# A change to a kernel

A Trainium2 kernel in raw Bass. Each change is traced through the code before it is run; then its result is given, and at the end why.

## The inputs

From the reference program:

~~~python
kernel_name = 'mk_xattn_ffn_d4_seqx_r8_7de162'
~~~

The reference program's inputs, by name, type and shape:

~~~text
x: float32 [16, 64, 256]
ctx_2048: float32 [16, 64, 256]
L0_xattn_w: float32 [256]
L0_xattn_u: float32 [256]
L0_ffn_W_gate: float32 [16, 256]
L0_ffn_W_qkv: float32 [768, 256]
L1_xattn_wq: float32 [256, 256]
L1_xattn_bq: float32 [256]
L1_xattn_wkv: float32 [512, 256]
L1_xattn_bkv: float32 [512]
L1_xattn_wp: float32 [256, 256]
L1_xattn_bp: float32 [256]
L1_ffn_input2: float32 [256, 256]
L1_ffn_scale: float32 []
L1_ffn_scale1: float32 []
L2_ffn_w_gate_up: float32 [2048, 256]
L2_ffn_w_proj: float32 [256, 1024]
L3_ffn_gate_w: float32 [8, 256]
L3_ffn_w1: float32 [8, 896, 256]
L3_ffn_w2: float32 [8, 256, 896]
L3_ffn_w3: float32 [8, 896, 256]
~~~

## The kernel

This version passes the check below. Parts that the changes do not touch are left out, as marked.

~~~python
from contextlib import ExitStack
import concourse.bass as bass
from concourse import mybir
F32 = mybir.dt.float32
BF16 = mybir.dt.bfloat16
I32 = mybir.dt.int32
U32 = mybir.dt.uint32
ALU = mybir.AluOpType
ACT = mybir.ActivationFunctionType
AX = mybir.AxisListType
P = 128
B, T, D = 16, 64, 256
N = B * T
# ... lines 14 to 44 left out
def program(nc, x, ctx_2048, ctx_channels, L0_xattn_w, L0_xattn_u, L0_ffn_W_gate, L0_ffn_W_qkv, L1_xattn_wq, L1_xattn_bq,
            L1_xattn_wkv, L1_xattn_bkv, L1_xattn_wp, L1_xattn_bp, L1_ffn_input2, L1_ffn_scale, L1_ffn_scale1,
            L2_ffn_w_gate_up, L2_ffn_w_proj, L3_ffn_gate_w, L3_ffn_experts, out):
    with ExitStack() as ctx:
# ... lines 49 to 61 left out
        identb = sb("identb", [P, P], BF16)
# ... lines 63 to 90 left out
        def ps(b, lo=0, hi=512):
            return bank[b // 2][:, 512 * (b % 2) + lo:512 * (b % 2) + hi]
# ... lines 93 to 100 left out
        ucol, wcol, nucol, nwcol, bqcol, bkcol = (carve(KC) for _ in range(6))
# ... lines 102 to 124 left out
        DEC, O, G, A, E, A2, E2, EV2, PS_, QS_, EV, DEN, NUM = ([carve(N + 4) for _ in range(KC)] for _ in range(13))
# ... lines 126 to 130 left out
        KBD = [[carve(HC, P) for _ in range(KC)] for _ in range(2)]
        wide = sb("wide", [P, 22 * D])
# ... lines 133 to 140 left out
        VBD = [aside(2 * 8 * 2 * (HD + 1)).rearrange("p (a b c) -> p a b c", a=2, b=8) for _ in range(2)]
        SS = [carve(H * T) for _ in range(2)]
        PR = [carve(H * T) for _ in range(2)]
# ... lines 144 to 158 left out
        QS = [carve(TU, D, dt=BF16) for _ in range(RING)]
# ... lines 160 to 163 left out
        qrest = [carve(D) for _ in range(2)]
# ... lines 165 to 170 left out
        q2 = carve(KC, D, dt=BF16, at=f8_at + 2 * KC * D)
# ... lines 172 to 184 left out
        s_f8 = Signals("f8_")
# ... lines 186 to 208 left out
        x6 = [carve(KC, N, dt=BF16) for _ in range(3)]
        silu = carve(512)
        H6B = [carve(H6) for _ in range(2)]
        HT6 = [carve(H6) for _ in range(2)]
# ... lines 213 to 217 left out
        PR7 = [carve(4, D) for _ in range(2)]
        VT7 = [carve(4, T) for _ in range(2)]
# ... lines 220 to 222 left out
        XT8 = wide[:, 0:KC * N].rearrange("p (c t) -> p c t", c=KC)
# ... lines 224 to 236 left out
        before = small(P // 2).bitcast(BF16)
# ... lines 238 to 333 left out
        def pool_attention(e, ch, s):
            def kbd(i):
                if NT * s + i >= 2:
                    e.wait_ge(s_att["scores_made"], NT * s + i - 1)
                for c in range(1 if s == 0 else KC):
                    src = kTs if s == 0 else KT[:, c, P * i:P * i + P]
                    last = e.tensor_tensor(KBD[i % 2][c], src.unsqueeze(1).broadcast_to([P, HC, P]),
                                           headmask.unsqueeze(2).broadcast_to([P, HC, P]), ALU.mult)
                last.then_inc(s_att["key_blocks"], 1)
            if s == 0:
                for t in range(NT + 1):
# ... lines 345 to 347 left out
                    if t < NT:
# ... lines 349 to 351 left out
                        e.tensor_copy(krep, SEL[:, t, 0:HD].unsqueeze(1).broadcast_to([P, HC, HD])).then_inc(s_att["key_repeated"], 1)
# ... lines 353 to 372 left out
        def pe_attention(e, s, token_to_channel, turn_half, project_half):
# ... lines 374 to 411 left out
            def scores(i):
# ... lines 413 to 426 left out
                for c in range(KC):
                    if s == 0:
                        e.matmul(sbank(i)[:, 512 * c:512 * c + 512], identb[:, :], causal.rearrange("p a b -> p (a b)"),
# ... lines 430 to 580 left out
        def vec_attention(e, ch, s):
# ... lines 582 to 599 left out
            def select(i):
# ... lines 601 to 614 left out
                ind = gate[:, 2, :].unsqueeze(2).broadcast_to([P, H, HD])
# ... lines 616 to 625 left out
            def shift(i):
# ... lines 627 to 633 left out
                e.tensor_tensor(SS[i % 2].rearrange("p (h m) -> p h m", m=T), src,
                                gate[:, 6, :].unsqueeze(2).broadcast_to([P, H, T]), ALU.subtract).then_inc(s_att["scores_shifted"], 1)
# ... lines 636 to 640 left out
            def normalise(i):
                e.wait_ge(s_att["values_made"], NT * s + i + 1)
                o = ps(4 + i % 2, 0, H * (HD + 1)).rearrange("p (h d) -> p h d", d=HD + 1)
                ch.link(e.reciprocal(rec.unsqueeze(2), o[:, :, HD:HD + 1]))
                out_ = o[:, :, 0:HD]
                if s == 0:
                    dst = OA[:, i, :]
                    e.tensor_tensor(dst.rearrange("p (h d) -> p h d", d=HD), out_,
                                    rec.unsqueeze(2).broadcast_to([P, H, HD]), ALU.mult).then_inc(s_att["out_normalised"], 1)
                    e.wait_ge(s_att["out_normalised"], i + 1)
                    xi = X[:, D * i:D * i + D]
                    e.tensor_tensor(xi, xi, dst, ALU.add).then_inc(x_done, 1)
                    if i % 4:
                        tile_stats(e, 2, i - 1)
                else:
                    ch.link(e.tensor_tensor(out_, out_, rec.unsqueeze(2).broadcast_to([P, H, HD]), ALU.mult))
                    quantise_in_psum(e, ch, out_, XN[:, D * i:D * i + D], gate[:, 7, 0:4]).then_inc(s_att["out_quantised"], 1)
            L = 1 if s == 0 else 0
            for t in range(NT + 5):
                for f, lag in ((shift, 1 + L), (normalise, 3 + L), (probs_T, 2 + L)):
                    if 0 <= t - lag < NT:
                        f(t - lag)
                if s == 0 and t == 0:
                    vec_f8_weights(e, ch)
                    for c in range(2):
                        vec_ternary_sums(e, ch, c)
                if s == 0 and t < NT:
                    select(t)
                if s == 0 and t == 0:
                    for c in range(2, TW // TCH):
                        vec_ternary_sums(e, ch, c)
                if s == 0 and t == NT:
                    e.wait_ge(x_done, NT + 4)
                    norm_variance(e, ch, 2, 0, 4, first=3)
                if s == 0 and t == NT + 1:
                    quantise_norm(0, 4)
                if s == 0 and t == NT + 3:
                    e.wait_ge(x_done, 2 * NT)
                    norm_variance(e, ch, 2, 4, NT, first=NT - 1)
                if s == 1 and t == 1:
                    quantise_norm(4, NT)
        def vec_middle(e, ch):
            def stats_behind(s, i, lo):
                if i > lo:
                    tile_stats(e, s, i - 1)
            def variance(s, lo, hi):
                e.wait_ge(x_done, NT * (s - 1) + hi)
                norm_variance(e, ch, s, lo, hi, first=hi - 1)
            def add_attention(lo, hi):
                e.wait_ge(s_att["bias_added"], NT)
                for i in range(lo, hi):
                    e.wait_ge(s_att["projected"], i + 2 - i % 2)
                    xi = X[:, D * i:D * i + D]
                    e.tensor_tensor(xi, xi, ps(i // 2, D * (i % 2), D * (i % 2) + D), ALU.add).then_inc(x_done, 1)
                    stats_behind(3, i, lo)
                variance(3, lo, hi)
            def add_f8(lo, hi):
                for i in range(lo, hi):
                    e.wait_ge(s_f8["projected"], i + 2 - i % 2)
                    xi = X[:, D * i:D * i + D]
                    e.scalar_tensor_tensor(xi, ps(i // 2, D * (i % 2), D * (i % 2) + D), fsc[:, 4:5], xi,
                                           ALU.mult, ALU.add).then_inc(x_done, 1)
                    stats_behind(4, i, lo)
                variance(4, lo, hi)
            def round_half(hf):
                cols = slice(N * hf, N * hf + N)
                e.wait_ge(s_xn, 3 * NT + 4 * hf + 4)
                ch.link(e.tensor_scalar(f8a, XN[:, cols], fsc[:, 0:1], None, ALU.mult))
                ch.link(round_f8(e, ch, f8a, f8b, q1[:, cols]))
                e.sem_inc(s_f8["norm_rounded"], 1)
            add_attention(0, 4)
            norm_tiles(e, 3, 0, 4)
            round_half(0)
            add_attention(4, NT)
            add_f8(0, 4)
            norm_tiles(e, 3, 4, NT)
            norm_tiles(e, 4, 0, 4)
            split_q(e, ch, 0, qrest[0])
            round_half(1)
            split_q(e, ch, 1, qrest[0])
            add_f8(4, NT)
            norm_tiles(e, 4, 4, NT)
        def vec_f8_weights(e, ch):
            e.wait_ge(s_f8["weights_loaded"], 48)
            ch.link(e.reciprocal(fsc[:, 2:4], fsc[:, 0:2]))
            ch.link(e.tensor_tensor(fsc[:, 4:5], fsc[:, 2:3], fsc[:, 3:4], ALU.mult))
# ... lines 727 to 733 stand in the diff
                    for j in range(4):
                        i = 4 * hf + j
                        last = e.transpose(ps(4 + KC * hf + c).bitcast(BF16)[:, P * j:P * j + P],
                                           q1[:, D * i + P * c:D * i + P * c + P], identb[:, :])
                    last.then_inc(s_f8["turned_in_psum"], 1)
                e.wait_ge(s_f8["weights_rounded"], 1)
                e.wait_ge(s_f8["turned_ready"], KC * hf + KC)
                e.wait_ge(x_done, 2 * NT + 4 * hf + 4)
                for i in range(4 * hf, 4 * hf + 4):
                    for c in range(KC):
# ... lines 744 to 749 stand in the diff
                    g = KC * hf + c
                    e.wait_ge(s_f8["turned_in_psum"], g + 1)
                    e.activation(q1T[:, c, 512 * hf:512 * hf + 512], ps(4 + g).bitcast(BF16)[:, 0:512], ACT.Copy).then_inc(s_f8["turned_ready"], 1)
            act_blanks(e, KS[2:4], True)
            e.wait_ge(s_att["projected"], NT)
            act_blanks(e, QS[0:2], False)
            turned_f8(0)
            act_blanks(e, QS[2:4], True)
            e.activation(VT1[:, :, :, DH:2 * DH], ident[:, 0:1].broadcast_to([P, KC * (UNITS + 1) * DH]).rearrange(
                "p (c u k) -> p c u k", c=KC, k=DH), ACT.Copy, bias=1.0, scale=0.0)
            e.activation(VT1[:, :, UNITS, 0:DH], ident[:, 0:KC * DH].rearrange("p (c k) -> p c k", c=KC), ACT.Copy,
                         bias=1.0, scale=0.0).then_inc(s_chan["value_columns"], 1)
            e.wait_ge(s_loaded["ctxT"], 16)
            e.activation(VT1[:, :, 0:UNITS, 0:DH], CT.rearrange("p c (u k) -> p c u k", k=DH), ACT.Copy)\
                .then_inc(s_chan["value_columns"], 1)
            turned_f8(1)
        ROWS = 9 * DH
        PAIRS = UNITS // 2
        TP5 = TU // 2
        QSCALE = DH ** -0.5
        def sp_parts(e, i, dram, parts, stored):
            for j in range(dram.shape[0]):
                e.dma_start(dram[j, :, TU * i:TU * i + TU, :].rearrange("k u d -> u k d"),
                            parts[j % 3][:, D * i:D * i + D]).then_inc(stored, 16)
        def sp_context_parts(e, i):
            e.wait_ge(s_chan["ctx_split"], 1 + 2 * i // NT)
            sp_parts(e, i, c_dram, cpart, s_chan["ctx_parts_stored"])
        def sp_first_keys(e):
            e.wait_ge(s_chan["fill_ready"], 1)
            e.wait_ge(s_chan["stack_blanks"], 1)
            for r in range(RING):
                e.dma_start(KS[r][ROWS:ROWS + 3, :, :], fill5[32:35, :].rearrange("p (u d) -> p u d", d=D))\
                    .then_inc(s_chan["key_ones"], 16)
            for i in range(RING):
                sp_stack_k(e, i)
        def sp_stack_k(e, i):
            if i >= RING:
                e.wait_ge(s_chan["scores_T_made"], TP5 * (i - RING + 1))
            for r in range(3):
                e.dma_start(KS[i % RING][3 * DH * r:3 * DH * (r + 1), :, :],
                            c_dram[r:r + 3, :, TU * i:TU * i + TU, :].rearrange("j k u d -> (j k) u d"))\
                    .then_inc(s_chan[f"stacked{i % RING}"], 16)
        def sp_stack_q(e, i):
            e.wait_ge(s_chan[f"norm_parts_stored{i % RING}"], 16 * 3 * (i // RING + 1))
            src = q_dram[:, :, TU * i:TU * i + TU, :].rearrange("j k u d -> (j k) (u d)")
            for r in range(3):
                e.dma_start(QS[i % RING][3 * DH * r:3 * DH * (r + 1), :, :].rearrange("p u d -> p (u d)"), src)\
                    .then_inc(s_chan[f"stacked{i % RING}"], 16)
            if i >= RING:
                e.dma_start(QS[i % RING][ROWS:ROWS + 3, :, :], fill5[0:3, :].rearrange("p (u d) -> p u d", d=D))\
                    .then_inc(s_chan[f"stacked{i % RING}"], 16)
        def sp_channel(e):
            def store(i):
                if i < NT:
                    e.wait_ge(s_chan["norm_split"], i + 1)
                    sp_parts(e, i, q_dram, qpart, s_chan[f"norm_parts_stored{i % RING}"])
            def stack(i):
                if i < NT:
                    if i >= RING:
                        sp_stack_k(e, i)
                    elif i == 0:
                        e.wait_ge(s_chan["stack_blanks"], 2)
                    sp_stack_q(e, i)
            for i in range(RING):
                store(i)
                stack(i)
            for i in range(NT + 2):
                if i < NT:
                    maxima_in(e, i)
                if 2 <= i < SETS + 2:
                    values_in(e, i - 2)
                if i >= 1:
                    stack(i + RING - 1)
                store(i + RING)
            for i in range(SETS, NT):
                values_in(e, i)
        def maxima_in(e, i):
            e.wait_ge(s_chan["maxima_split"], i + 1)
            for j in range(3):
                e.dma_start(QS[i % RING][ROWS + j:ROWS + j + 1, :, :].rearrange("j u d -> j (u d)"),
# ... lines 830 to 862 left out
        def act_blanks(e, stacks, signal):
            for s in stacks:
                rows = s[64:P, :, :].rearrange("p u d -> p (u d)").bitcast(F32)
                last = e.activation(rows, ident[64:P, 0:1].broadcast_to([P - 64, STACK]), ACT.Copy, scale=0.0)
# ... lines 867 to 884 left out
        def pair_steps(fns):
            for w in range(PAIRS + max(lag for _, lag in fns) + 1):
# ... lines 887 to 889 left out
        def pe_channel(e):
            e.wait_ge(x_done, 3 * NT + 4)
            e.wait_ge(s_f8["turned_ready"], 2 * KC)
# ... lines 893 to 1016 left out
        def spread(ap):
            return ap.unsqueeze(2).broadcast_to([P, TCH // GROUP, GROUP])
# ... lines 1019 to 1113 left out
        def act_ternary(e, ch, turned):
            for g, (dst, _) in enumerate(t6_blocks()):
# ... lines 1116 to 1135 left out
        def pe_ternary(e, token_to_channel):
            e.wait_ge(s_chan["probs_ready"], PAIRS)
            e.wait_ge(s_chan["values_copied"], 4 * NT)
            for g, (_, blocks) in enumerate(t6_blocks()):
# ... lines 1140 to 1142 left out
                for j, b in enumerate(blocks):
                    last = e.transpose(ps(g % 4 + 4).bitcast(BF16)[:, P * j:P * j + P], b, identb[:, :])
# ... lines 1145 to 1270 left out
        def pool_experts(e, ch):
# ... lines 1272 to 1275 left out
            ch.link(e.tensor_copy(before, before_f))
# ... lines 1277 to 1305 left out
        def vec_experts(e, ch):
# ... lines 1307 to 1309 left out
            def per_tile(a):
                return a.unsqueeze(2).broadcast_to(wide_e)
            def per_expert(a):
                return a.unsqueeze(1).broadcast_to(wide_e)
# ... lines 1314 to 1347 left out
                                    r["cnt"].rearrange("p e t -> p t e"), ALU.add))
            ch.link(e.tensor_tensor(r["pos"], r["pos"], per_expert(v["base"]), ALU.add))
            for k, o in enumerate(("o1", "o2")):
                ch.link(e.tensor_tensor(r["sel"], r["pos"], r[o], ALU.mult))
                ch.link(e.tensor_reduce(posk[:, k, :], r["sel"], AX.X, ALU.add))
            ch.link(e.tensor_scalar(slot_of, posk, 1.0 / P, -(P - 1) / (2.0 * P), ALU.mult, ALU.add))
            ch.link(e.tensor_scalar(slot_of, slot_of, MAGIC, None, ALU.add))
            ch.link(e.tensor_scalar(slot_of, slot_of, MAGIC, None, ALU.subtract))
            ch.link(e.scalar_tensor_tensor(lane_of, slot_of, -float(P), posk, ALU.mult, ALU.add))
            ch.link(e.tensor_tensor(hi_hot[:, :, 0, :], slot_no.unsqueeze(1).broadcast_to([P, 2 * NT, SLOTS]),
                                    slot_of.rearrange("p k t -> p (k t)").unsqueeze(2).broadcast_to([P, 2 * NT, SLOTS]), ALU.is_equal))
            ch.link(e.tensor_tensor(hi_hot[:, :, 1, :], hi_hot[:, :, 0, :],
                                    tile_base.unsqueeze(2).broadcast_to([P, 2 * NT, SLOTS]), ALU.mult))
            ch.link(e.tensor_scalar(hi_hot[:, :, 0, :], hi_hot[:, :, 0, :], lane_1, None, ALU.mult))
            for k in range(2):
                e.tensor_tensor(lo_hot[:, NT * k:NT * k + NT, :], lane_no.unsqueeze(1).broadcast_to([P, NT, P]),
                                lane_of[:, k, :].unsqueeze(2).broadcast_to([P, NT, P]), ALU.is_equal).then_inc(s_moe["rows_marked"], 1)
            ch.link(e.tensor_tensor(cmp8, tile_no.unsqueeze(2).broadcast_to([P, SLOTS, E8]),
                                    v["end"].unsqueeze(1).broadcast_to([P, SLOTS, E8]), ALU.is_ge))
            ch.link(e.tensor_reduce(etf, cmp8, AX.X, ALU.add))
            ch.link(e.tensor_scalar(etf, etf, E8 - 1.0, float(ESIZE), ALU.min, ALU.mult))
            e.tensor_copy(etab[:, :], etf).then_inc(s_moe["tile_experts"], 1)
            e.wait_ge(s_moe["rows_summed"], 1)
            ch.link(e.tensor_copy(spare, ps(3, SLOTS, 2 * SLOTS)))
            ch.link(e.scalar_tensor_tensor(source, ps(3, 0, SLOTS), -1.0, spare, ALU.add, ALU.add))
            ch.link(e.scalar_tensor_tensor(spare, source, 0.0, spare_row, ALU.is_lt, ALU.mult))
            ch.link(e.tensor_tensor(source, source, spare, ALU.add))
            ch.link(e.tensor_copy(to_row[:, :], source))
            e.tensor_scalar(from_row[:, :], to_row[:, :], N - 1, None, ALU.bitwise_and).then_inc(s_moe["rows_known"], 1)
            def hidden(s, par):
                if later(s, 2):
                    e.wait_ge(s_moe["hidden_turned"], s - 1)
                for hf in range(2):
                    cols = slice(I8 // 2 * hf, I8 // 2 * (hf + 1))
                    e.wait_ge(s_moe["silu_ready"], 2 * s + hf + 1)
                    e.tensor_tensor(HB8[par][:, cols], silu8[:, cols], bank[hf][:, 512:512 + I8 // 2], ALU.mult)\
                        .then_inc(s_moe["hidden_ready"], 1)
            def hidden_T(s, par):
                e.wait_ge(s_moe["hidden_turned"], s + 1)
                if later(s, 2):
                    e.wait_ge(s_moe["down_made"], s - 1)
                e.tensor_copy(HT8[par][:, 512:I8], bank[2][:, 512:I8]).then_inc(s_moe["hidden_T_vector"], 1)
            def result(s, par):
                e.wait_ge(s_moe["down_made"], s + 1)
                if later(s, 2):
                    e.wait_ge(s_moe[f"results_stored{par}"], 8 * (s - par))
                e.tensor_copy(yb[par], ps(7, 0, D)).then_inc(s_moe["results_ready"], 1)
            slot_steps(e, [(hidden_T, 2), (result, 3), (hidden, 1)])
            for i in range(NT):
                e.wait_ge(s_moe[f"results_in{i // 2}"], 32)
                xi = X[:, D * i:D * i + D]
                ch.link(e.scalar_tensor_tensor(xi, YG[:, 0, i, :], weight8[:, 0, i:i + 1], xi, ALU.mult, ALU.add))
                e.scalar_tensor_tensor(xi, YG[:, 1, i, :], weight8[:, 1, i:i + 1], xi, ALU.mult, ALU.add).then_inc(x_done, 1)
        def act_experts(e, turned):
            turned(XT8, 0, "moe")
            e.wait_ge(s_moe["logits_shifted"], 1)
            e.activation(route["ex"], route["lg"], ACT.Exp).then_inc(s_moe["logits_exp"], 1)
            e.wait_ge(s_xn, 8 * NT)
            e.dma_start(xn_dram.rearrange("(t p) d -> p t d", p=P), XN[:, :].rearrange("p (t d) -> p t d", d=D))\
                .then_inc(s_moe["norm_stored"], 16)
            e.wait_ge(s_moe["tile_experts"], 1)
            e.wait_ge(s_moe["rows_known"], 1)
            def rows_T(s, par):
                e.wait_ge(s_moe["rows_turned"], s + 1)
                if later(s, 2):
                    e.wait_ge(s_moe["gate_up_made"], 2 * s - 2)
                e.activation(xbT[par], ps(6, 0, D), ACT.Copy).then_inc(s_moe["rows_T_ready"], 1)
            def gate_silu(s, par):
                for hf in range(2):
                    e.wait_ge(s_moe["gate_up_made"], 2 * s + hf + 1)
                    if later(s, 1):
                        e.wait_ge(s_moe["hidden_ready"], 2 * s + hf - 1)
                    e.activation(silu8[:, I8 // 2 * hf:I8 // 2 * (hf + 1)], bank[hf][:, 0:I8 // 2], ACT.Silu)\
                        .then_inc(s_moe["silu_ready"], 1)
            def hidden_T(s, par):
                e.wait_ge(s_moe["hidden_turned"], s + 1)
                if later(s, 2):
                    e.wait_ge(s_moe["down_made"], s - 1)
                e.activation(HT8[par][:, 0:512], bank[2][:, 0:512], ACT.Copy).then_inc(s_moe["hidden_T_scalar"], 1)
            slot_steps(e, [(rows_T, 0), (hidden_T, 2), (gate_silu, 1)])
# ... lines 1428 to 1433 stand in the diff
            for i in range(NT):
                for c in range(KC):
# ... lines 1436 to 1449 stand in the diff
                e.wait_ge(s_moe[f"rows_in{par}"], 8 * (s - par) + 16)
                if later(s, 1):
                    e.wait_ge(s_moe["rows_T_ready"], s)
                for c in range(KC):
                    last = e.transpose(ps(6, P * c, P * c + P), xb[par][:, P * c:P * c + P], ident[:, :])
                last.then_inc(s_moe["rows_turned"], 1)
            def expert(s):
                return e.value_load(etab[0:1, bass.ds(s, 1)], min_val=0, max_val=(E8 - 1) * ESIZE)
            def gate_up(s, par):
                off = expert(s)
                e.wait_ge(s_moe["rows_T_ready"], s + 1)
                hw = I8 // 2
                for hf in range(2):
                    if later(s, 1):
                        e.wait_ge(s_moe["hidden_ready"], 2 * s + hf - 1)
                    for c in range(KC):
                        for gu in range(2):
                            last = e.matmul(bank[hf][:, 512 * gu:512 * gu + hw], xbT[par][:, P * c:P * c + P],
                                            region[:, bass.ds(off + (2 * gu + c) * I8 + hw * hf, hw)],
                                            start=(c == 0), stop=(c == KC - 1))
                    last.then_inc(s_moe["gate_up_made"], 1)
            def hidden_T(s, par):
                e.wait_ge(s_moe["hidden_ready"], 2 * s + 2)
                if later(s, 1):
                    e.wait_ge(s_moe["hidden_T_scalar"], s)
                    e.wait_ge(s_moe["hidden_T_vector"], s)
                for k in range(I8 // P):
                    last = e.transpose(bank[2][:, P * k:P * k + P], HB8[par][:, P * k:P * k + P], ident[:, :])
                last.then_inc(s_moe["hidden_turned"], 1)
            def down(s, par):
                off = expert(s)
                e.wait_ge(s_moe["hidden_T_scalar"], s + 1)
                e.wait_ge(s_moe["hidden_T_vector"], s + 1)
                if later(s, 1):
                    e.wait_ge(s_moe["results_ready"], s)
                for k in range(I8 // P):
                    last = e.matmul(ps(7, 0, D), HT8[par][:, P * k:P * k + P],
                                    region[:, bass.ds(off + 4 * I8 + D * k, D)], start=(k == 0), stop=(k == I8 // P - 1))
                last.then_inc(s_moe["down_made"], 1)
            slot_steps(e, [(rows_T, 0), (down, 3), (hidden_T, 2), (gate_up, 1)])
        block = ctx.enter_context(nc.Block())
        def tiles_in(e, hf, dst, src, what):
            e.dma_start(dst[:, 4 * D * hf:4 * D * hf + 4 * D].rearrange("p (t d) -> p t d", d=D),
                        src[8 * hf:8 * hf + 8].rearrange("(t b) s d -> (b s) t d", b=2)).then_inc(s_loaded[what], 16)
        def wkv_cols(c, hf, lead=0):
            return slice(512 * hf + lead, 512 * hf + 512 + lead)
        UNITS_WKV = [(c, hf) for hf in range(2) for c in range(KC)]
        @block.sync
        def _(e):
            for hf in range(2):
                tiles_in(e, hf, X[:, :], x, f"x{hf}")
            e.dma_start(wq_raw, L1_xattn_wq.rearrange("(r p) d -> p r d", p=P)).then_inc(s_loaded["wqp"], 16)
            e.dma_start(wp_raw, L1_xattn_wp.rearrange("(r p) d -> p r d", p=P)).then_inc(s_loaded["wqp"], 16)
            e.dma_start(CT, ctx_channels).then_inc(s_loaded["ctxT"], 16)
            for dst, src in ((bqcol, L1_xattn_bq), (bkcol, L1_xattn_bkv[0:D])):
                e.dma_start(dst, src.rearrange("(c p) -> p c", p=P), allow_slow_non_contiguous=True).then_inc(s_loaded["wkv"], 16)
            for dst, src in ((bvrow, L1_xattn_bkv[D:2 * D]), (bprow, L1_xattn_bp)):
                e.dma_start(dst, src.partition_broadcast(P)).then_inc(s_loaded["wkv"], 16)
            e.dma_start(C.rearrange("p (t d) -> p t d", d=D),
                        ctx_2048.rearrange("(t b) s d -> (b s) t d", b=2)).then_inc(s_loaded["ctx"], 16)
            e.dma_start(wqkvT, L0_ffn_W_qkv).then_inc(s_loaded["wqkv"], 16)
            e.dma_start(wgT, L0_ffn_W_gate).then_inc(s_loaded["wqkv"], 16)
            e.dma_start(wkvT, L1_xattn_wkv).then_inc(s_loaded["wkv"], 16)
            e.wait_ge(x_done, NT)
            e.dma_start(q2_raw, L1_ffn_input2.rearrange("(c p) d -> p c d", p=P)).then_inc(s_f8["weights_loaded"], 16)
            e.dma_start(fsc[:, 0:1], L1_ffn_scale.unsqueeze(0).partition_broadcast(P)).then_inc(s_f8["weights_loaded"], 16)
            e.dma_start(fsc[:, 1:2], L1_ffn_scale1.unsqueeze(0).partition_broadcast(P)).then_inc(s_f8["weights_loaded"], 16)
            for c in range(TW // TCH):
                sp_ternary_load(e, c)
            for i in range(NT):
                sp_context_parts(e, i)
            sp_first_keys(e)
            sp_channel(e)
            sp_experts(e)
            for j in (0, 2):
                results_in(e, j)
            out_tiles = out.rearrange("(t b) s d -> t (b s) d", b=2)
            for i in range(NT):
                e.wait_ge(x_done, NT * (STAGES - 1) + i + 1)
                e.dma_start(out_tiles[i], X[:, D * i:D * i + D]).then_inc(s_out, 16)
            e.wait_ge(s_out, 16 * NT)
        @block.gpsimd
        def _(e):
# ... lines 1533 to 1537 left out
            e.tensor_copy(identb[:, :], ident[:, :]).then_inc(s_ident, 1)
# ... lines 1539 to 1549 left out
            ch.link(e.tensor_copy(causal, causal_f.unsqueeze(1).broadcast_to([P, HC, T])))
# ... lines 1551 to 1580 left out
        def _(e):
# ... lines 1582 to 1613 left out
            for g, (_, srcs) in enumerate(blocks):
# ... lines 1615 to 1639 left out
        def _(e):
# ... lines 1641 to 1658 left out
            for c in range(KC):
                ch.link(e.activation(DEC[c][:, 0:N], ident[:, 0:1].broadcast_to([P, N]), ACT.Identity, bias=wcol[:, c:c + 1], scale=0.0))
# ... lines 1661 to 1689 left out
        def _(e):
# ... lines 1691 to 1786 left out
~~~

## The check

Each version is built for the chip and then run in the instruction-level simulator with its race detector on. The run must end, and the outputs must be finite and agree with the reference within bounds. A version can fail by a data race, a semaphore race, a deadlock, NaN or inf, wrong values, a read of memory that it has not written, or a refusal by the build. The simulator fills memory that was never written with NaN and refuses most reads of bytes that still belong to an earlier tile.

## Change 1, to the kernel above

~~~diff
--- before.py
+++ after.py
@@ -727,7 +727,12 @@
             w = q2_raw.rearrange("p a b -> p (a b)")
             ch.link(e.tensor_scalar(w, w, fsc[:, 1:2], None, ALU.mult))
             round_f8(e, ch, w, q2_tmp, q2.rearrange("p a b -> p (a b)")).then_inc(s_f8["weights_rounded"], 1)
+        def pe_warm(e, b, n):
+            for _ in range(n):
+                e.matmul(ps(b), identb[:, :], q2.rearrange("p a b -> p (a b)"), start=True, stop=True)
         def pe_f8(e):
+            e.wait_ge(s_f8["weights_rounded"], 1)
+            pe_warm(e, 6, 12)
             for hf in range(2):
                 e.wait_ge(s_f8["norm_rounded"], hf + 1)
                 for c in range(KC):
@@ -744,6 +749,7 @@
                         last = e.matmul(ps(i // 2, D * (i % 2), D * (i % 2) + D), q1T[:, c, P * i:P * i + P], q2[:, c, :],
                                         start=(c == 0), stop=(c == KC - 1))
                     last.then_inc(s_f8["projected"], 1)
+                pe_warm(e, 4, (36, 6)[hf])
         def act_f8(e):
             def turned_f8(hf):
                 for c in range(KC):
@@ -1428,6 +1434,9 @@
             for j in (1, 3):
                 results_in(e, j)
         def pe_experts(e, token_to_channel):
+            def pe_idle(n):
+                for _ in range(n):
+                    e.matmul(ps(4), before, XT8[:, 0, 0:256].bitcast(BF16), start=True, stop=True)
             token_to_channel(XN, 0, s_xn, 7 * NT)
             e.wait_ge(s_turned, TURN["moe"] + 4)
             e.wait_ge(s_moe["router_loaded"], 16)
@@ -1436,14 +1445,17 @@
                     last = e.matmul(ps(5, E8 * i, E8 * i + E8), XT8[:, c, P * i:P * i + P], gwT[:, c, :], start=(c == 0),
                                     stop=(c == KC - 1))
             last.then_inc(s_moe["logits_in_psum"], 1)
+            pe_idle(10)
             e.wait_ge(s_moe["choices_made"], 1)
             e.matmul(ps(6, 0, 64), before, cnt_b, start=True, stop=True)
             e.matmul(ps(6, 64, 128), onesb, cnt_b, start=True, stop=True).then_inc(s_moe["ranks_made"], 1)
+            pe_idle(18)
             for j in range(2 * NT):
                 e.wait_ge(s_moe["rows_marked"], 1 + j // NT)
                 last = e.matmul(ps(3, 0, 2 * SLOTS), lo_hot[:, j, :], hi_hot[:, j, :, :].rearrange("p v s -> p (v s)"),
                                 start=(j == 0), stop=(j == 2 * NT - 1))
             last.then_inc(s_moe["rows_summed"], 1)
+            pe_idle(14)
             e.wait_ge(s_moe["tile_experts"], 1)
             e.wait_ge(s_moe["experts_loaded"], 16 * E8)
             def rows_T(s, par):
~~~

### Trace

1. Hunk by hunk.
   - Hunk 1 adds `pe_warm`: bf16 matmuls with `identb` stationary and `q2` (KC*D = 512 columns) moving, into `ps(b)`. `pe_f8` gains a wait on `s_f8["weights_rounded"]` and 12 matmuls into `ps(6)`.
   - Hunk 2 adds 36, then 6, matmuls into `ps(4)` after each half's `projected` increments.
   - Hunk 3 defines `pe_idle`: `before` stationary, `XT8[:, 0, 0:256].bitcast(BF16)` moving, into `ps(4)`.
   - Hunk 4 calls it 10, 18 and 14 times. No semaphore is incremented by any new line.

2. Are the operands of `pe_warm` legal? `q2 = carve(KC, D, dt=BF16, ...)` flattens to 512 columns. The output `ps(b)` is 512 fp32, one 2 KiB bank. Both operands are bf16. The shape fits.

3. Is `q2` written before the 12 matmuls? `round_f8(... q2 ...).then_inc(s_f8["weights_rounded"], 1)` is the writer, and the new wait is for 1. `vec_f8_weights` is called at s == 0, t == 0 and depends on three weight DMAs (48), so no later PE result is needed. The wait neither hangs nor leaves `q2` unwritten.

4. Can `ps(6)` still be read by another engine at the 12 matmuls? In `pe_f8` it is next used at hf = 1, c = 0 (4+2+0 = 6), after these on the same queue. Its earlier readers in attention are in lines left out, so their ordering cannot be established here.

5. `ps(4)` after hf = 0: the transpose for g = 0 was copied out by ACT with `then_inc(s_f8["turned_ready"], 1)`, and PE waited for KC*0+KC = 2. Both banks 4 and 5 are drained. At hf = 1 the transposes use 6 and 7, and PE waits for 4. Six further matmuls into bank 4 therefore meet no ACT read. Projections use `ps(i // 2)`, banks 0 to 3. The results are overwritten by later `start=True` groups, as the Trainium skill's PSUM page describes for a first matmul.

6. Could `q2` be overwritten during the last six reads, which follow `projected` = 8? It is a carved region, and the later carves' offsets are left out; no printed line overwrites it there.

7. `pe_idle` in shape: 256 fp32 words reinterpreted as bf16 give 512 columns, and `before` is `small(P // 2).bitcast(BF16)`, 128 columns. The output fits `ps(4)`. The router needs all turned halves, `s_turned` at `TURN["moe"] + 4`, so XT8 is written before the read. `ps(5, E8 * i, ...)` holds logits in another bank, and `ps(6)` and `ps(3)` hold counts and row sums; none is bank 4.

8. Who writes `before`? `pool_experts` has `ch.link(e.tensor_copy(before, before_f))`. The old first read stood after `e.wait_ge(s_moe["choices_made"], 1)`. The new first call stands ahead of it, after only `s_turned`, the waits in `token_to_channel(XN, 0, s_xn, 7 * NT)` and `router_loaded`. None of the printed waits names this copy. Whether Pool's earlier work orders it through `s_xn` is in lines left out. This access is a possible race.

9. What numbers does the moving operand hold? XT8 is a view of `wide`, declared as `sb("wide", [P, 22 * D])` with no dtype. The column count settles it: XT8 is multiplied as is for logits and transposed from XN with `ident`, while the diff bitcasts 256 elements to reach bf16. So each fp32 word becomes two bf16 values. The high half is a normal truncated number. The low half is mantissa bits 15..0, whose bits 14..7 serve as the bf16 exponent.

10. Do those low halves contain an all-ones exponent? Normalised activations have essentially arbitrary low mantissa bits, so about 1 in 256 is inf or NaN. One call reads 128 * 256 = 32768 low halves, giving about 128 such values. With 128 partitions contracted, an odd column has about a 40% chance of meeting one. Zeros in `before` do not mask them: 0 times inf is NaN. Some of the 256 odd columns therefore become NaN in `ps(4)`, on every schedule.

11. Does the junk reach an output? Nothing printed reads `ps(4)` after these matmuls, so output values would stay right. The check, however, also names NaN or inf met on the way, and the matmul's own PSUM result is such a place.

12. Weighing: hunks 1 and 2 close on `weights_rounded` and `turned_ready` except for unseen users of bank 6 and `q2`. The early read of `before` is a possible race. The reinterpreted XT8 makes non-finite products at the first `pe_idle`, independent of schedule. A non-finite value on the way is the forecast, with the early `before` read the next candidate.

Verdict before the run: it produces NaN or inf (chance of passing: 27 in 100).

### Result

The version produced NaN or inf.

~~~text
NonfiniteError: wide has 119 nan elements, 0.18157958984375%
~~~

## Trying a fix

Steps 9 and 10 found it: `wide` is read through `XT8[:, 0, 0:256].bitcast(BF16)`, whose 128 * 512 = 65536 elements make 119 NaN exactly the 0.18157958984375% reported. A finite operand is needed; `identb` is bf16 by declaration and as stationary it also closes step 8's early read of `before`.

~~~diff
--- before.py
+++ after.py
@@ -1436,6 +1436,6 @@
         def pe_experts(e, token_to_channel):
             def pe_idle(n):
-                for _ in range(n):
-                    e.matmul(ps(4), before, XT8[:, 0, 0:256].bitcast(BF16), start=True, stop=True)
+                for k in range(4 * n):
+                    e.matmul(ps(4, P * (k % 4), P * (k % 4) + P), identb[:, :], identb[:, :], start=True, stop=True)
             token_to_channel(XN, 0, s_xn, 7 * NT)
             e.wait_ge(s_turned, TURN["moe"] + 4)
~~~

`identb` holds only zeros and ones and PE already uses it in `pe_ternary`, so each product is finite and neither `before` nor `wide` is read early. Four 128-column matmuls replace each 512-column one, covering the same columns of bank 4. The operands' shapes match. What remains is a race that the first fault hid: an earlier reader of bank 4, or the late reads of `q2`, in left-out lines. That risk is moderate, since the original call chose the same bank. Chance of passing: 80 in 100.

The patched version passed the check.

The pass confirms that finite operands clear the refusal, and nothing in it was run on a chip. The patch removes the non-finite operand that the message names, and adds no order. The race that the try expected to remain was not reported. Swapping `before` goes beyond the message: no run showed step 8's race. The fillers now number 40, 72 and 56, and their moving data is an identity, not activations. No hunk was tested alone.

## Why change 1 failed

The deciding rule, that a non-finite operand is an error, comes from the message; the check lists NaN or inf as a failure without saying where. That each fp32 word is read as two bf16 values comes from the code. Before the change, no printed line read `XT8` as bf16: the router takes `XT8` as it is.

On a chip (not run) the junk would stay in bank 4, half of `bank[2]`. There `hidden_T` transposes rewrite columns 0:512 before ACT reads them, and the Trainium skill's PSUM page says a `first_mm` write overwrites. No printed line carries it to an output, so only the checker objects.

The trace in hindsight. Steps 9 and 10 decided the case, and 32768, about 128 and about 40% recount correctly. Step 10's "odd column" is off if columns count from 0: the lower half of a word is the first of its two bf16 values, so the low halves are the even columns. The count does not change.

Step 11 is false at "Nothing printed reads `ps(4)` after these matmuls": `e.activation(HT8[par][:, 0:512], bank[2][:, 0:512], ACT.Copy)` reads that bank, after fresh transposes. Its place for the error, "the matmul's own PSUM result", is not where the message puts it: the operand in `wide` was caught. Its claim that the check names NaN or inf "met on the way" also goes beyond the check's words, which require finite outputs and list NaN or inf as a failure; the message is what shows an intermediate value being tested.

Step 9 inferred the fp32 type of `wide`; the message's percentage supports it. Step 8's early read of `before` is gone from the patched version, so its pass neither shows nor excludes a race there. Steps 4 and 6 rested on left-out lines, and their lines stand unchanged in the patched version; the pass closes them for the simulator only.

To carry over. When a matmul reads fp32 data through a bitcast to bf16, check the low halves as bf16 numbers: about 1 in 256 arbitrary ones is non-finite, and this check rejects the operand even when the result is junk.
